# A change to a kernel

A Trainium2 kernel in raw Bass. Each change is traced through the code before it is run; then its result is given, and at the end why.

## The inputs

From the reference program:

~~~python
kernel_name = 'mk_decoder_preln_d2_seqx_r8_1dfb91'
~~~

The reference program's inputs, by name, type and shape:

~~~text
x: float32 [8, 128, 128]
ctx_1024: float32 [8, 128, 128]
mask_Bx1xSxS2_ik1: int32 [8, 1, 128, 128]
L0_attn_W_in: float32 [128, 128]
L0_attn_W_val: float32 [128, 128]
L0_attn_W_q: float32 [128, 128]
L0_attn_W_mix: float32 [4, 128]
L0_attn_W_rout: float32 [128, 128]
L0_attn_W_up: float32 [128, 128]
L0_attn_W_gate: float32 [128, 128]
L0_attn_W_down: float32 [128, 128]
L0_attn_logit_decay: float32 [4, 32]
L0_attn_initial_state: float32 [4, 32]
L0_xattn_Wq: float32 [128, 128]
L0_xattn_bq: float32 [128]
L0_xattn_Wk: float32 [128, 128]
L0_xattn_bk: float32 [128]
L0_xattn_Wv: float32 [128, 128]
L0_xattn_bv: float32 [128]
L0_xattn_Wo: float32 [128, 128]
L0_xattn_bo: float32 [128]
L0_ffn_router_w: float32 [16, 128]
L0_ffn_bias: float32 [16]
L0_ffn_gate_w: float32 [16, 128, 128]
L0_ffn_up_w: float32 [16, 128, 128]
L0_ffn_down_w: float32 [16, 128, 128]
L0_ffn_sh_gate_w: float32 [128, 256]
L0_ffn_sh_up_w: float32 [128, 256]
L0_ffn_sh_down_w: float32 [256, 128]
L1_attn_lt_w_in: float32 [384, 128]
L1_attn_lt_b_in: float32 [384]
L1_attn_lt_w_out: float32 [128, 128]
L1_attn_lt_b_out: float32 [128]
L1_attn_st_w_in: float32 [384, 128]
L1_attn_st_b_in: float32 [384]
L1_attn_st_w_out: float32 [128, 128]
L1_attn_st_b_out: float32 [128]
L1_attn_protos: float32 [8, 128]
L1_attn_fus_w: float32 [128, 256]
L1_attn_fus_b: float32 [128]
L1_ffn_centroids: float32 [8, 128]
L1_ffn_W1: float32 [8, 128, 512]
L1_ffn_b1: float32 [8, 512]
L1_ffn_W2: float32 [8, 512, 128]
L1_ffn_b2: float32 [8, 128]
~~~

## The kernel

This version passes the check below. Parts that the changes do not touch are left out, as marked.

~~~python
from contextlib import ExitStack
import concourse.bass as bass
from concourse import mybir
F32 = mybir.dt.float32
F16 = mybir.dt.float16
BF16 = mybir.dt.bfloat16
I32 = mybir.dt.int32
ALU = mybir.AluOpType
ACT = mybir.ActivationFunctionType
X = mybir.AxisListType.X
B, S, D = 8, 128, 128
H, HD = 16, 8
G, J = 4, 4
SLOT = 32
SPLIT_ROWS = 24
BITS = 6
MAX_SCALE = 256.0
BIG = float(2 ** 100)
# ... lines 19 to 25 left out
SEGS = 8
# ... lines 27 to 30 left out
        self.kind, self.i, self.n, self.norm = kind, i, n, norm
def one(ap):
    return ap.rearrange("p a n -> p (a n)")
def program(nc, A, out):
    ctx = ExitStack()
    with ctx:
        def sb(name, shape, dt=F32):
            return ctx.enter_context(nc.sbuf_tensor(name, shape, dt))
# ... lines 39 to 43 left out
        xn = sb("xn", [128, B, D])
        xnT_all = sb("xnT_all", [128, B * S])
        xnT = sb("xnT", [128, 2 * S])
# ... lines 47 to 52 left out
        ident_h = sb("ident_h", [128, 128], F16)
# ... lines 54 to 60 left out
        wb = sb("wb", [128, 6 * D])
        wd = sb("wd", [128, 10 * D + SEGS])
# ... lines 63 to 77 left out
        mix_rep = sb("mix_rep", [128, B, D])
        ctxT = sb("ctxT", [128, 2, 2, S])
        ctx_tok = sb("ctx_tok", [128, 2, 2, D])
        mask_in = sb("mask_in", [128, 2, 2, S], I32)
# ... lines 82 to 89 stand in the diff
        ones_pad = sb("ones_pad", [128, 160])
        qkT = sb("qkT", [128, 2, 8, S], F16)
        qmT = sb("qmT", [128, 2, G, S], F16)
# ... lines 93 to 98 stand in the diff
        longT = sb("longT", [128, 2, S])
        short = sb("short", [128, 2, D])
        shortT = sb("shortT", [128, 2, S])
        lone = sb("lone", [128, 2, 2])
        lone_x = sb("lone_x", [128, 2, D])
        seg_m = sb("seg_m", [128, 2, 4])
        seg_c = sb("seg_c", [128, 2, SEGS])
        onehot = sb("onehot", [128, 2, SEGS], F16)
        seg_cnt = sb("seg_cnt", [128, 2, SEGS])
        seg_code = sb("seg_code", [128, 2, 2 * BITS, SEGS])
        seg_bits = sb("seg_bits", [128, 2, 2 * BITS])
        masked = sb("masked", [128, 2, S])
        mask_any = sb("mask_any", [128, 2, 2])
        mask_b = sb("mask_b", [128, 2, 2, S], BF16)
        rstd_any = sb("rstd_any", [128, B])
        sg = sb("sg", [128, B, E0])
        sg_b = sb("sg_b", [128, B, E0])
        pairs = sb("pairs", [128, B * 4, 6])
        grp = sb("grp", [128, B, 4])
# ... lines 118 to 146 left out
        sc = [pb("sc0", 1024), pb("sc1", 1024)]
        bk4, bk5, bk6, bk7 = (pb(f"bk{n}", 512) for n in (4, 5, 6, 7))
        bk7h = bk7[:, :].bitcast(F16)
# ... lines 150 to 154 left out
        own = lambda a: a.rearrange("p (i c) -> p i c", c=40)[:, :, 0:HD]
        ld_x, ld_wa, ld_wb, ld_const = (sem(n) for n in ("ld_x", "ld_wa", "ld_wb", "ld_const"))
        ld_ctx_t, ld_ctx, ld_mask = ([sem(f"{n}_{k}") for k in "ab"] for n in ("ld_ctx_t", "ld_ctx", "ld_mask"))
# ... lines 158 to 162 left out
        ln_stats, ln_step, xn_done, xnT_ps, xnT_sb, x_done, x_end = (
            sem(n) for n in ("ln_stats", "ln_step", "xn_done", "xnT_ps", "xnT_sb", "x_done", "x_end"))
        (a_mix_ps, a_mix, a_mixT, a_sub, a_exp, a_proj, a_sig, a_silu, a_upd, a_scan, a_upg, a_qs, a_rs, a_read,
         a_out) = (
            sem("a_" + n) for n in ("mix_ps", "mix", "mixT", "sub", "exp", "proj", "sig", "silu", "upd", "scan",
                                    "upg", "qs", "rs", "read", "out"))
        qk_ps, v_ps, rope_m, rope_rd, qkv_sb, v_sb = (
            sem(n) for n in ("qk_ps", "v_ps", "rope_m", "rope_rd", "qkv_sb", "v_sb"))
        u_hi, u_lo, u_stack_ps, u_qkT, u_s, u_max, u_mhi, u_m, u_qm_ps, u_qmT = (
            sem("u_" + n) for n in ("hi", "lo", "stack_ps", "qkT", "s", "max", "mhi", "m", "qm_ps", "qmT"))
# ... lines 173 to 182 stand in the diff
        c_whi, c_wlo, c_gu, c_silu, c_act, c_ghi, c_glo, c_y, c_acc = (
            sem("c_" + n) for n in ("whi", "wlo", "gu", "silu", "act", "ghi", "glo", "y", "acc"))
        f_whi, f_wlo, f_h, f_gelu, f_hi_d, f_hi_a, f_lo, f_y, f_acc = (
            sem("f_" + n) for n in ("whi", "wlo", "h", "gelu", "hi_d", "hi_a", "lo", "y", "acc"))
        XN_B, XN_C, XN_D, XN_F = 8, 16, 24, 40
# ... lines 188 to 192 left out
        UNITS_D = 8
        KIND = {"cross": 0, "long": 0, "segment": 1, "given": 2}
        OUT_B = 4
        OUT_D = 6
        def cross(i):
            return Pair("cross", i, 2 * i, i)
        def long(j):
            return Pair("long", j, UNITS_D + 4 * j, j)
        def segment(j):
            return Pair("segment", j, UNITS_D + 2 + 4 * j, None)
        def given(j):
            return Pair("given", j, UNITS_D + 2 * B + 2 * j, B // 2 + j)
        def slot_of(p):
            return (4 if p.kind == "given" else 0) + 2 * (p.i % 2)
        def place(n):
# ... lines 208 to 215 stand in the diff
            return qkv[:, s, 0:D], qkv[:, s, D:2 * D], qkv[:, s, 2 * D:]
        def attention_b(stage):
# ... lines 218 to 222 left out
        def attention_de(stage):
# ... lines 224 to 226 left out
            at = lambda t: order[t] if 0 <= t < count else None
# ... lines 228 to 233 left out
        B_QK, B_V, B_O = 0, 512, 640
# ... lines 235 to 239 left out
        def _(sp):
# ... lines 241 to 288 left out
        def _(pool):
# ... lines 290 to 325 left out
            heads = lambda a: a.rearrange("p (h c) -> p h c", c=HD)
            def copy_values(p, s):
                n = p.n + s
                _, _, v = parts(p, s)
                if p.kind == "cross":
                    pool.wait_ge(v_sb, n + 1)
                elif p.kind == "given":
                    pool.wait_ge(ld_ctx[p.i % 2], 16 * (p.i // 2) + 16)
                else:
                    pool.wait_ge(qkv_sb, n + 1 - UNITS_D)
                if n >= 2:
                    pool.wait_ge(u_av, n - 1)
# ... lines 338 to 348 stand in the diff
            def finish_norm(nxt):
                at = slot_of(nxt)
                rsqrt((LN_B if nxt.kind == "cross" else LN_D) + nxt.norm, 2, at=at)
                if nxt.kind == "given":
                    pool.wait_ge(e_any, 3 * nxt.i + 3)
                    pool.tensor_tensor(rstd_any[:, at:at + 2], rstd[:, at:at + 2], mask_any[:, :, 1], ALU.mult)\
                        .then_inc(e_q, 1)
            def stage(r, p, q, nxt=None, late=None, ahead=None, last=None):
# ... lines 357 to 367 stand in the diff
                    weights1_low(0, 0)
                    weights1_low(1, 1)
# ... lines 370 to 376 stand in the diff
                pool.wait_ge(c_ghi, n + 1)
                pool.tensor_tensor(gated_lo[:, k % DEPTH, :], gated[:, k % DEPTH, :], gated_hi[:, k % DEPTH, :],
# ... lines 379 to 402 left out
        def _(act):
            def evac_xT(dst, src, count):
                act.wait_ge(xnT_ps, count)
                act.activation(dst, src, ACT.Copy).then_inc(xnT_sb, 1)
# ... lines 407 to 427 left out
            def weights_high(e, count, slot):
# ... lines 429 to 432 left out
                act.activation(w0_hi[:, slot, :], w0[:, slot, :], ACT.Copy).then_inc(c_whi, 1)
            def weights1_high(e, count, slot):
# ... lines 435 to 437 left out
                act.activation(w1_hi[:, slot, :], w1[:, slot, 0:1024], ACT.Copy).then_inc(f_whi, 1)
            for e in range(DEPTH):
                weights_high(e, 1, e)
            def exp(n, half):
                act.wait_ge(u_st, 2 * n + 2 - half)
                act.activation(probs[:, n % 2, half, :], sc[half][:, :], ACT.Exp, scale=HD ** -0.5).then_inc(u_exp, 1)
            def values_in(r, s):
# ... lines 445 to 451 stand in the diff
                act.activation(qkv[:, s, :], bk5[:, 0:384], ACT.Copy).then_inc(qkv_sb, 1)
            def stacks(n, s):
                act.wait_ge(u_stack_ps, n + 1)
                act.activation(qkT[:, s, :, :].rearrange("p a b -> p (a b)"), bk7h, ACT.Copy).then_inc(u_qkT, 1)
            def stacks_m(n, s):
                act.wait_ge(u_qm_ps, n + 1)
# ... lines 458 to 465 stand in the diff
                if r and r.kind == "cross":
                    values_in(r, 0)
                if late:
                    act.wait_ge(d_shT_ps, late.i + 1)
                    act.activation(shortT[:, :, :].rearrange("p s t -> p (s t)"), bk4[:, 0:256], ACT.Copy)\
# ... lines 471 to 494 stand in the diff
                    weights1_high(0, 1, 0)
                    weights1_high(1, 1, 1)
# ... lines 497 to 503 left out
            def gated_high(n, k):
                act.wait_ge(c_act, n + 1)
                act.activation(gated_hi[:, k % DEPTH, :], gated[:, k % DEPTH, :], ACT.Copy).then_inc(c_ghi, 1)
# ... lines 507 to 558 left out
        def _(pe):
# ... lines 560 to 564 left out
            def add_bias(dst, at, width):
                pe.matmul(dst, ones_h[:, :], bias[:, at:at + width], start=True, stop=True)
# ... lines 567 to 608 left out
            def stack_T(p, s):
                n = p.n + s
                pe.wait_ge(u_lo, n + 1)
                if n >= 2:
# ... lines 613 to 623 stand in the diff
                wide = dst.rearrange("p (g q) -> p g q", g=G)
                if swap:
                    pe.matmul(wide, mask, ident_b[:, :].unsqueeze(1).to_broadcast([128, G, S]), start=True, stop=True)
                else:
                    pe.matmul(wide, ident_b[:, :], mask.unsqueeze(1).to_broadcast([128, G, S]), start=True, stop=True)
            def heads(p, s, half, rows, stationary, moving, swap):
                mask = p.kind == "given"
                if mask:
                    for jj in range(2):
                        mask_pass(sc[half][:, jj * 512:(jj + 1) * 512], mask_b[:, p.i % 2, s, :], swap)
                for g in range(G):
                    for jj in range(2):
                        r = slice(32 * (2 * half + jj), 32 * (2 * half + jj) + rows)
                        mm = pe.matmul(sc[half][:, jj * 512 + g * 128:jj * 512 + (g + 1) * 128],
                                       stationary(r, g), moving(r, g), start=not mask, stop=True,
                                       skip_group_check=mask)
                return mm
            def scores(p, s, half):
                n = p.n + s
                rows = SPLIT_ROWS + BITS if p.kind == "segment" else SPLIT_ROWS
                pe.wait_ge(u_qkT, n + 1)
                if p.kind == "given":
                    pe.wait_ge(e_mask, p.i + 1)
                if half == 0 and n >= 2:
                    pe.wait_ge(u_exp, 2 * n - 2)
                if half == 1 and n >= 1:
                    pe.wait_ge(u_exp, 2 * n - 1)
                heads(p, s, half, rows, lambda r, g: qkT[r, s, g, :], lambda r, g: qkT[r, s, 4 + g, :],
                      False).then_inc(u_s, 1)
            def scores_T(q, s, half, more):
                n = q.n + s
                pe.wait_ge(u_qmT, n + 1)
                if half == 0 and more:
                    pe.wait_ge(u_max, 2 * n + 3)
# ... lines 658 to 669 stand in the diff
                for i in (2 * half + 1, 2 * half):
                    for g in range(G):
                        c = slice((i % 2 * G + g) * 128, (i % 2 * G + g + 1) * 128)
# ... lines 673 to 687 stand in the diff
                if half == 0:
                    mm.then_inc(u_av, 1)
            def normed(r):
                if r.kind == "cross":
                    if r.i:
                        pe.wait_ge(rope_rd, r.n)
                    transposes(bk5[:, 0:256], XN_B + r.n, 2, at=slot_of(r))
                else:
                    if r.i:
                        pe.wait_ge(qkv_sb, 4 * r.i)
                    transposes(bk5[:, 0:256], XN_D + 2 * r.norm, 2, at=slot_of(r))
            def inputs(r, s, q):
                if r.kind == "cross":
                    pe.wait_ge(ld_ctx_t[r.i % 2], 16 * (r.i // 2) + 16)
                    pe.wait_ge(xnT_sb, XT_B + r.i + 1)
                    if s == 1:
                        pe.wait_ge(rope_rd, r.n + 1)
                    context = ctxT[:, r.i % 2, s, :]
                    add_bias(bk5[:, :], B_QK, 512)
                    out_q = bk5[:, :].rearrange("p (a b c) -> p a b c", a=2, b=2)
                    for k, lhs in enumerate((xnT[:, s * S:(s + 1) * S], context)):
                        mm = pe.matmul(out_q[:, :, k, :], lhs,
# ... lines 710 to 722 stand in the diff
                    if s == 1 or r.kind == "segment":
                        pe.wait_ge(qkv_sb, r.n + s - UNITS_D)
# ... lines 725 to 747 stand in the diff
                        pe.wait_ge(x_end, q.i)
                    for s in range(2):
                        mm = pe.transpose(bk4[:, 256 + 128 * s:384 + 128 * s], aoT[:, 2, s, :], ident[:, :])
                    mm.then_inc(given_ps, 1)
                if q.kind == "cross":
                    pe.wait_ge(x_done, 2 + q.i)
                    for s in range(2):
                        dst = bk4[:, 256 + 128 * s:384 + 128 * s]
                        add_bias(dst, B_O, 128)
                        mm = pe.matmul(dst, aoT[:, 0, s, :], wb[:, 5 * D:], start=False, stop=True,
                                       skip_group_check=True)
                    mm.then_inc(o_ps, 1)
            def late_projections(late, r):
# ... lines 761 to 767 stand in the diff
                    dst = bk4[:, 256 + 128 * s:384 + 128 * s]
                    add_bias(dst, B_STO, 128)
                    mm = pe.matmul(dst, aoT[:, 1, s, :], wd[:, 7 * D:8 * D], start=False, stop=True,
                                   skip_group_check=True)
                mm.then_inc(d_short_ps, 1)
            def late_transposes(late):
                pe.wait_ge(d_short, late.i + 1)
                pe.wait_ge(d_long, late.i + 1)
                for s in range(2):
                    mm = pe.transpose(bk4[:, 128 * s:128 * s + 128], short[:, s, :], ident[:, :])
                mm.then_inc(d_shT_ps, 1)
            def late_fusion(late):
                pe.wait_ge(d_shT, late.i + 1)
                for s in range(2):
                    dst = bk4[:, 256 + 128 * s:384 + 128 * s]
                    add_bias(dst, B_FUS, 128)
                    pe.matmul(dst, longT[:, s, :], wd[:, 8 * D:9 * D], start=False, stop=False,
                              skip_group_check=True)
                    mm = pe.matmul(dst, shortT[:, s, :], wd[:, 9 * D:10 * D], start=False, stop=True,
# ... lines 787 to 840 stand in the diff
            pe.wait_ge(made, 4)
# ... lines 842 to 911 left out
            def mixed(n, k, first):
# ... lines 913 to 917 left out
                for b in range(HALF):
                    t = slice(b * 128, (b + 1) * 128)
                    dst = (bk4, bk5)[h][:, t]
                    for fc in range(FC1):
                        c = slice(512 + fc * 128, 512 + (fc + 1) * 128)
                        pe.matmul(dst, hid_hi[:, h, fc, t], w1_hi[:, slot, c], start=b == 0 and fc == 0, stop=False,
                                  skip_group_check=True)
                        pe.matmul(dst, hid_hi[:, h, fc, t], w1_lo[:, slot, c], start=False, stop=False,
                                  skip_group_check=True)
# ... lines 927 to 969 left out
        def _(dve):
# ... lines 971 to 1024 left out
            for h in range(2):
                t = slice(h * 512, (h + 1) * 512)
                dve.wait_ge(a_silu, h + 1)
                dve.tensor_tensor(cand[:, t], cand[:, t], wg[:, t], ALU.mult).then_inc(a_upd, 1)
            for h in range(2):
# ... lines 1030 to 1037 left out
                dve.tensor_tensor(wg[:, t], (bank_a, bank_b)[h], states[:, t], ALU.mult).then_inc(a_qs, 1)
                dve.wait_ge(a_proj, 9 + h)
                dve.wait_ge(a_silu, 3 + h)
                dve.tensor_tensor(local_gate[:, t], (bank_c, bank_d)[h], local_gate[:, t], ALU.mult).then_inc(a_upg, 1)
                dve.wait_ge(a_mixT, 1)
                dve.wait_ge(a_rs, h + 1)
                dve.tensor_tensor(states[:, t], (bk6, bk7)[h][:, :], wg[:, t], ALU.mult).then_inc(a_read, 1)
            for h in range(2):
                xs = x_all[:, HALF * h:HALF * (h + 1), :].rearrange("p b d -> p (b d)")
                dve.wait_ge(a_out, h + 1)
                dve.tensor_tensor(xs, (bk4, bk5)[h][:, :], xs, ALU.add).then_inc(x_done, 1)
                if h == 0:
# ... lines 1050 to 1072 stand in the diff
                dve.wait_ge(u_mhi, n + 1)
                dve.scalar_tensor_tensor(slots[:, :, :, top + 1], m, -1.0 / MAX_SCALE, slots[:, :, :, top],
                                         ALU.mult, ALU.subtract).then_inc(u_m, 1)
            def normalise(q, s):
# ... lines 1077 to 1084 left out
                dve.tensor_tensor(aoT[:, KIND[q.kind], s, :], AV, inv_sum[:, s, :], ALU.mult).then_inc(u_norm, 1)
            def rotate(p, s):
# ... lines 1087 to 1097 stand in the diff
                each = lambda a: a.unsqueeze(2).to_broadcast([128, 2, SEGS])
# ... lines 1099 to 1111 stand in the diff
                code = small[:, 24:].rearrange("p (c e) -> p c e", e=SEGS)
                for s in range(2):
# ... lines 1114 to 1146 stand in the diff
                if i:
                    dve.wait_ge(e_mask, i)
                dve.tensor_scalar(masked[:, :, :], mask_in[:, i % 2, :, :], 0, None, ALU.is_equal).then_inc(e_any, 1)
                dve.wait_ge(e_any, 3 * i + 1)
# ... lines 1151 to 1163 stand in the diff
                    dve.wait_ge(o_ps, q.i + 1)
                    dve.tensor_tensor(both(q.i), at, both(q.i), ALU.add).then_inc(x_done, 1)
                elif q.kind == "given":
                    dve.wait_ge(given_ps, q.i + 1)
                    dve.tensor_tensor(both(q.i), at, both(q.i), ALU.add).then_inc(x_end, 1)
                elif q.kind == "segment":
                    dve.wait_ge(o_ps, OUT_B + q.i + 1)
# ... lines 1171 to 1176 stand in the diff
                op.then_inc(d_short, 1)
            def low_part(ffn, h):
                t = slice(h * 512, (h + 1) * 512)
                dve.wait_ge(x_hi, X_HI[ffn] + h + 1)
# ... lines 1181 to 1200 stand in the diff
                    dve.wait_ge(x_done, OUT_D + nxt.i + 1)
                norm_stats(2 * nxt.i, 2, (LN_B if nxt.kind == "cross" else LN_D) + nxt.norm, at=slot_of(nxt))
            def stage(r, p, q, nxt=None, late=None, ahead=None, last=None):
                if p:
# ... lines 1205 to 1219 stand in the diff
                    if ahead == LN_C:
                        dve.wait_ge(x_done, 4)
# ... lines 1222 to 1227 left out
                    maxima(p, 1, 0)
                if late:
# ... lines 1230 to 1235 stand in the diff
                    norm_apply(0, 4, ahead, at=4)
                if nxt and late:
                    start_norm(nxt)
                if nxt:
                    at, scale = slot_of(nxt), rstd
                    if nxt.kind == "given":
# ... lines 1242 to 1257 stand in the diff
                    if last == LN_C:
                        dve.wait_ge(x_done, 5)
# ... lines 1260 to 1267 left out
            dve.wait_ge(x_done, 2 + B // 2)
# ... lines 1269 to 1276 left out
            def top(k, values, rest, width):
# ... lines 1278 to 1310 left out
            def route_groups():
                other = grp[:, :, :].unsqueeze(2).to_broadcast([128, B, 4, 4])
                own = grp[:, :, :].unsqueeze(3).to_broadcast([128, B, 4, 4])
# ... lines 1314 to 1467 left out
~~~

## The check

Each version is built for the chip and then run in the instruction-level simulator with its race detector on. The run must end, and the outputs must be finite and agree with the reference within bounds. A version can fail by a data race, a semaphore race, a deadlock, NaN or inf, wrong values, a read of memory that it has not written, or a refusal by the build. The simulator fills memory that was never written with NaN and refuses most reads of bytes that still belong to an earlier tile. The race detector takes semaphore waits and drains, with what follows from them, as order. Queue order serves between TensorE's matmuls and transposes, except in the row-tile case below; on another engine it does not order a compute instruction's write after an earlier compute instruction's read, whatever the distance. It also counts as data races, when nothing orders them, two engines on one PSUM bank and 32-partition quadrant, reads included; two matmuls from different row tiles of one tiling mode into one bank and quadrant; and two Pool instructions in which different Q7 cores both read or both write the same 16 partitions, the cores being counted from each operand's start partition. A wait on an engine's compute instruction covers its earlier compute instructions. Most reads of SBUF or PSUM bytes last written under another tensor's name are refused, padding included.

## Change 1, to the kernel above

~~~diff
--- before.py
+++ after.py
@@ -82,8 +82,6 @@
         qkv = sb("qkv", [128, 2, 3 * D])
         rope_c = sb("rope_c", [128, 2, 2 * D])
         rope_s = sb("rope_s", [128, 2, 2 * D])
-        q_stack = sb("q_stack", [128, 2, H * SLOT], F16)
-        k_stack = sb("k_stack", [128, 2, H * SLOT], F16)
         q_seg = sb("q_seg", [128, 2, H * SLOT], F16)
         k_seg = sb("k_seg", [128, 2, H * SLOT], F16)
         v_pad = sb("v_pad", [128, 2, G, 160])
@@ -93,6 +91,7 @@
         smax = sb("smax", [128, 2, H])
         probs = sb("probs", [128, 2, 2, 1024])
         p_hi = sb("p_hi", [128, 2, 2, 1024], F16)
+        q_stack, k_stack = (p_hi[:, k, :, :].rearrange("p h (n c) -> p (h n) c", c=H * SLOT) for k in range(2))
         p_lo = sb("p_lo", [128, 2, 2, 1024], F16)
         inv_sum = sb("inv_sum", [128, 2, S])
         aoT = sb("aoT", [128, 3, 2, S])
@@ -173,10 +172,10 @@
         u_st, u_exp, u_vpad, u_av, u_rsum, u_norm = (
             sem("u_" + n) for n in ("st", "exp", "vpad", "av", "rsum", "norm"))
         o_ps, given_ps = (sem(n) for n in ("o_ps", "given_ps"))
-        (d_seg_ps, d_onehot, d_bits_m, d_bits, d_cnt_ps, d_long, d_short_ps, d_lx, d_short, d_shT_ps,
+        (d_seg_ps, d_onehot, d_bits_m, d_bits, d_cnt_ps, d_long, d_short_ps, d_lx, d_alone, d_short, d_shT_ps,
          d_shT, e_mask, e_q, e_any) = (
             sem(n) for n in ("d_seg_ps", "d_onehot", "d_bits_m", "d_bits", "d_cnt_ps", "d_long",
-                             "d_short_ps", "d_lx", "d_short", "d_shT_ps", "d_shT", "e_mask", "e_q", "e_any"))
+                             "d_short_ps", "d_lx", "d_alone", "d_short", "d_shT_ps", "d_shT", "e_mask", "e_q", "e_any"))
         r_ps, r_low, r_exp, r_gates, gT_ps, gT_sb, b2_ps, chained = (
             sem(n) for n in ("r_ps", "r_low", "r_exp", "r_gates", "gT_ps", "gT_sb", "b2_ps", "chained"))
         x_hi, x_lo = sem("x_hi"), sem("x_lo")
@@ -208,8 +207,11 @@
             return (n % 2, n // 2) if n < 4 else (n // 2, n % 2)
         def last_of_half(n):
             return max((m for m in range(n) if place(m)[1] == place(n)[1]), default=None)
-        def stacks_of(p):
-            return (q_seg, k_seg, SPLIT_ROWS + BITS) if p.kind == "segment" else (q_stack, k_stack, SPLIT_ROWS)
+        def stacks_of(p, s):
+            if p.kind == "segment":
+                return q_seg[:, s, :], k_seg[:, s, :], SPLIT_ROWS + BITS
+            at = 2 * (p.i % 2) + s
+            return q_stack[:, at, :], k_stack[:, at, :], SPLIT_ROWS
         def parts(p, s):
             if p.kind == "given":
                 return xn[:, slot_of(p) + s, :], ctx_tok[:, p.i % 2, s, :], ctx_tok[:, p.i % 2, s, :]
@@ -338,11 +340,57 @@
                 pool.sem_inc(wait_held_p, 1)
                 pool.tensor_copy(v_pad[:, s, :, :].rearrange("p g (i c) -> p g i c", c=40)[:, :, :, 0:HD],
                                  v.rearrange("p (g i c) -> p g i c", g=G, c=HD)).then_inc(u_vpad, 1)
+            def split_high(p, s):
+                n = p.n + s
+                q, k, _ = parts(p, s)
+                q_all, k_all, _ = stacks_of(p, s)
+                qs = q_all.rearrange("p (h a c) -> p h a c", a=4, c=HD)
+                ks = k_all.rearrange("p (h a c) -> p h a c", a=4, c=HD)
+                twice = lambda a: heads(a).unsqueeze(2).to_broadcast([128, H, 2, HD])
+                if p.kind == "cross":
+                    pool.wait_ge(rope_rd, n + 1)
+                    pool.tensor_tensor(qkv[:, s, 0:2 * D], rope_c[:, s, :], rope_s[:, s, :], ALU.add).then_inc(rope_m, 1)
+                    pool.wait_ge(rope_m, n + 1)
+                elif p.kind == "given":
+                    pool.wait_ge(ld_ctx[p.i % 2], 16 * (p.i // 2) + 16)
+                    pool.wait_ge(xn_done, XN_D + 2 * p.norm + s + 1)
+                else:
+                    pool.wait_ge(qkv_sb, n + 1 - UNITS_D)
+                if n >= 4:
+                    pool.wait_ge(u_qm_ps, n - 3)
+                pool.tensor_copy(qs[:, :, 0:2, :], twice(q))
+                pool.tensor_copy(ks[:, :, 0:3:2, :], twice(k)).then_inc(u_hi, 1)
+            def segment_rows(p):
+                pool.wait_ge(d_bits_m, p.i + 1)
+                for k, stack in enumerate((q_seg, k_seg)):
+                    for s in range(2):
+                        row = stack[:, s, :].rearrange("p (h c) -> p h c", c=SLOT)[:, :, SPLIT_ROWS:SPLIT_ROWS + BITS]
+                        op = pool.tensor_copy(row, seg_bits[:, s:s + 1, k * BITS:(k + 1) * BITS]
+                                             .to_broadcast([128, H, BITS]))
+                op.then_inc(d_bits, 1)
+            def alone(p):
+                i = p.i
+                pool.wait_ge(d_lx, 7 * i + 7)
+                if i:
+                    pool.wait_ge(d_short, i)
+                pool.tensor_scalar(lone[:, :, 0], seg_m[:, :, 2], 1.0, None, ALU.is_equal)
+                pool.tensor_scalar(lone[:, :, 1], seg_m[:, :, 2], 1.0, None, ALU.is_gt).then_inc(d_alone, 1)
+                pool.wait_ge(d_alone, 2 * i + 1)
+                for s in range(2):
+                    op = pool.tensor_scalar(lone_x[:, s, :], xn[:, slot_of(p) + s, :], lone[:, s, 0:1], None, ALU.mult)
+                op.then_inc(d_alone, 1)
+            def inputs_given(p):
+                i = p.i
+                pool.wait_ge(e_any, 3 * i + 3)
+                for s in range(2):
+                    op = pool.tensor_scalar(mask_b[:, i % 2, s, :], masked[:, s, :], mask_any[:, s, 1:2], -BIG, ALU.mult,
+                                            ALU.mult)
+                op.then_inc(e_mask, 1)
             def split_low(r, s):
-                q_all, k_all, _ = stacks_of(r)
+                q_all, k_all, _ = stacks_of(r, s)
                 qq, kk, _ = parts(r, s)
-                qs = q_all[:, s, :].rearrange("p (h c) -> p h c", c=SLOT)
-                ks = k_all[:, s, :].rearrange("p (h c) -> p h c", c=SLOT)
+                qs = q_all.rearrange("p (h c) -> p h c", c=SLOT)
+                ks = k_all.rearrange("p (h c) -> p h c", c=SLOT)
                 pool.wait_ge(u_hi, r.n + s + 1)
                 pool.tensor_tensor(qs[:, :, 16:24], heads(qq), qs[:, :, 0:8], ALU.subtract)
                 pool.tensor_tensor(ks[:, :, 8:16], heads(kk), ks[:, :, 0:8], ALU.subtract).then_inc(u_lo, 1)
@@ -357,11 +405,16 @@
                 if p:
                     copy_values(p, 0)
                 if r:
+                    if r.kind == "segment":
+                        segment_rows(r)
+                    split_high(r, 0)
                     split_low(r, 0)
                 if nxt and not late:
                     finish_norm(nxt)
                 if p:
                     copy_values(p, 1)
+                if r and r.kind == "given":
+                    inputs_given(r)
                 if ahead:
                     rsqrt(ahead, 4, at=4)
                 if ahead == LN_F:
@@ -370,7 +423,10 @@
                 if nxt and late:
                     finish_norm(nxt)
                 if r:
+                    split_high(r, 1)
                     split_low(r, 1)
+                if r and r.kind == "segment":
+                    alone(r)
             rsqrt(LN_B, 2)
             attention_b(stage)
             def gated_low(n, k):
@@ -445,7 +501,7 @@
                 if r.n >= 2:
                     act.wait_ge(u_vpad, r.n - 1 + s)
                 act.wait_ge(v_ps, r.n + s + 1)
-                act.activation(qkv[:, s, 2 * D:], bk6[:, 384:512], ACT.Copy).then_inc(v_sb, 1)
+                act.activation(qkv[:, s, 2 * D:], bk4[:, 0:128], ACT.Copy).then_inc(v_sb, 1)
             def inputs(r, s):
                 act.wait_ge(u_vpad, r.n - 1 + s)
                 act.wait_ge(qk_ps, r.n + s + 1)
@@ -458,8 +514,13 @@
                 act.activation(qmT[:, s, :, :].rearrange("p a b -> p (a b)"), bk7h[:, 0:512], ACT.Copy)\
                    .then_inc(u_qmT, 1)
             def stage(r, p, q, nxt=None, late=None, ahead=None, last=None):
+                own = r and r.kind in ("long", "segment")
                 if r and r.kind in ("cross", "long"):
                     evac_xT(xnT[:, :], bk5[:, 0:256], (XT_B if r.kind == "cross" else XT_D) + r.i + 1)
+                if q:
+                    stacks_m(q.n + 1, 1)
+                if own:
+                    inputs(r, 0)
                 if q:
                     exp(q.n + 1, 1)
                     exp(q.n + 1, 0)
@@ -471,24 +532,20 @@
                        .then_inc(d_shT, 1)
                 if p:
                     stacks(p.n + 1, 1)
-                if r and r.kind in ("long", "segment"):
-                    inputs(r, 0)
-                if p:
                     stacks_m(p.n, 0)
+                if own:
+                    inputs(r, 1)
+                if p:
                     exp(p.n, 1)
                     exp(p.n, 0)
+                if r and r.kind == "cross":
+                    values_in(r, 1)
                 if r:
-                    if r.kind == "cross":
-                        values_in(r, 1)
                     stacks(r.n, 0)
-                    if r.kind in ("long", "segment"):
-                        inputs(r, 1)
                 if q and q.kind == "segment":
                     act.wait_ge(d_short_ps, q.i + 1)
                     act.activation(longT[:, :, :].rearrange("p s t -> p (s t)"), bk4[:, 0:256], ACT.Identity,
                                    bias=lt_bo[:, 0:1]).then_inc(d_long, 1)
-                if p:
-                    stacks_m(p.n + 1, 1)
                 if ahead:
                     evac_parts(ahead, 0)
                 if ahead == LN_F:
@@ -613,11 +670,11 @@
                     pe.wait_ge(u_qmT, n - 1)
                 if s == 0 and p.kind == "segment":
                     pe.wait_ge(d_bits, p.i + 1)
-                q_all, k_all, _ = stacks_of(p)
+                q_all, k_all, _ = stacks_of(p, s)
                 for g in range(G):
-                    pe.transpose(bk7h[:, g * 128:(g + 1) * 128], q_all[:, s, g * 128:(g + 1) * 128], ident_h[:, :])
+                    pe.transpose(bk7h[:, g * 128:(g + 1) * 128], q_all[:, g * 128:(g + 1) * 128], ident_h[:, :])
                 for g in range(G):
-                    mm = pe.transpose(bk7h[:, 512 + g * 128:640 + g * 128], k_all[:, s, g * 128:(g + 1) * 128],
+                    mm = pe.transpose(bk7h[:, 512 + g * 128:640 + g * 128], k_all[:, g * 128:(g + 1) * 128],
                                       ident_h[:, :])
                 mm.then_inc(u_stack_ps, 1)
             def mask_pass(dst, mask, swap):
@@ -658,12 +715,12 @@
                 heads(q, s, half, SLOT, lambda r, g: qkT[r, s, 4 + g, :], lambda r, g: qmT[r, s, g, :],
                       True).then_inc(u_st, 1)
             def stack_maxima(p, s, following):
-                n, q_all = p.n + s, stacks_of(p)[0]
+                n, q_all = p.n + s, stacks_of(p, s)[0]
                 pe.wait_ge(u_m, n + 1)
                 if following:
                     pe.wait_ge(u_qkT, n + 2)
                 for g in range(G):
-                    mm = pe.transpose(bk7h[:, g * 128:(g + 1) * 128], q_all[:, s, g * 128:(g + 1) * 128],
+                    mm = pe.transpose(bk7h[:, g * 128:(g + 1) * 128], q_all[:, g * 128:(g + 1) * 128],
                                       ident_h[:, :])
                 mm.then_inc(u_qm_ps, 1)
             def products(s, half, dst, table):
@@ -673,15 +730,13 @@
                         mm = pe.matmul(dst[32 * g:32 * g + 32, :], table(g, 32 * i), probs[:, s, half, c],
                                        start=dst is AV and i == J - 1, stop=i == 0, skip_group_check=True)
                 return mm
-            def values(n, s, half, r):
+            def values(n, s, half):
                 own_v = lambda g, at: v_pad[:, s, g, at:at + 32]
                 own_one = lambda g, at: ones_pad[:, at:at + 32]
                 if half == 1:
                     pe.wait_ge(u_vpad, n + 1)
                     if n >= 1:
                         pe.wait_ge(u_norm, n)
-                    if r and r.kind == "cross":
-                        pe.wait_ge(v_sb, r.n + 2 - s)
                 pe.wait_ge(u_exp, 2 * n + 2 - half)
                 products(s, half, AV, own_v)
                 mm = products(s, half, SUMS, own_one)
@@ -710,13 +765,6 @@
                                        wb[:, 2 * k * D:2 * (k + 1) * D].rearrange("p (a c) -> p a c", a=2),
                                        start=False, stop=True, skip_group_check=True)
                     mm.then_inc(qk_ps, 1)
-                    if s == 1:
-                        pe.wait_ge(v_sb, r.n + 1)
-                    if q:
-                        pe.wait_ge(u_norm, q.n + 1 + s)
-                    add_bias(bk6[:, 384:512], B_V, 128)
-                    pe.matmul(bk6[:, 384:512], context, wb[:, 4 * D:5 * D], start=False, stop=True,
-                              skip_group_check=True).then_inc(v_ps, 1)
                 elif r.kind in ("long", "segment"):
                     at, bias = (0, B_LT) if r.kind == "long" else (3, B_ST)
                     pe.wait_ge(xnT_sb, XT_D + r.i + 1)
@@ -725,23 +773,33 @@
                     add_bias(bk5[:, 0:384], bias, 384)
                     pe.matmul(bk5[:, 0:384], xnT[:, s * S:(s + 1) * S], wd[:, at * D:(at + 3) * D],
                               start=False, stop=True, skip_group_check=True).then_inc(qk_ps, 1)
-                    if s == 1 and r.kind == "long":
-                        if r.i >= 1:
-                            pe.wait_ge(d_lx, 9 * r.i - 3)
-                        if r.i >= 2:
-                            pe.wait_ge(x_done, OUT_D + r.i - 1)
-                        for k in range(2):
-                            mm = pe.matmul(bk4[:, 384 + 8 * k:392 + 8 * k], xnT[:, k * S:(k + 1) * S], wd[:, 10 * D:],
-                                           start=True, stop=True)
-                        mm.then_inc(d_seg_ps, 1)
+            def values_of(r, s, q):
+                if s == 1:
+                    pe.wait_ge(v_sb, r.n + 1)
+                elif q:
+                    pe.wait_ge(x_done, 2 + q.i)
+                add_bias(bk4[:, 0:128], B_V, 128)
+                pe.matmul(bk4[:, 0:128], ctxT[:, r.i % 2, s, :], wb[:, 4 * D:5 * D], start=False, stop=True,
+                          skip_group_check=True).then_inc(v_ps, 1)
+            def logits_of_segments(r):
+                if r.i >= 1:
+                    pe.wait_ge(d_lx, 7 * r.i - 1)
+                if r.i >= 2:
+                    pe.wait_ge(x_done, OUT_D + r.i - 1)
+                for k in range(2):
+                    mm = pe.matmul(bk4[:, 384 + 8 * k:392 + 8 * k], xnT[:, k * S:(k + 1) * S], wd[:, 10 * D:],
+                                   start=True, stop=True)
+                mm.then_inc(d_seg_ps, 1)
             def segments(r):
                 pe.wait_ge(d_onehot, r.i + 1)
                 for s in range(2):
                     mm = pe.matmul(bk4[:, 400 + 8 * s:408 + 8 * s], ones_f[:, :], onehot[:, s, :],
                                    start=True, stop=True)
                 mm.then_inc(d_cnt_ps, 1)
-            def outputs(q):
+            def outputs(q, r):
                 pe.wait_ge(u_norm, q.n + 2)
+                if r and r.kind == "cross":
+                    pe.wait_ge(v_sb, r.n + 2)
                 if q.kind == "given":
                     pe.wait_ge(x_done, OUT_D + B // 2)
                     if q.i:
@@ -761,7 +819,7 @@
                 pe.wait_ge(u_norm, late.n + 2)
                 pe.wait_ge(x_done, OUT_D + late.i)
                 if r.kind == "segment":
-                    pe.wait_ge(d_lx, 9 * r.i + 6)
+                    pe.wait_ge(d_lx, 7 * r.i + 6)
                 pe.matmul(bk4[:, 0:256], wd[:, 6 * D:7 * D], aoT[:, 0, :, :].rearrange("p s t -> p (s t)"),
                           start=True, stop=True)
                 for s in range(2):
@@ -787,54 +845,62 @@
                                    skip_group_check=True)
                 mm.then_inc(o_ps, 1)
             def stage(r, p, q, nxt=None, late=None, ahead=None, last=None):
+                plain = not r or r.kind == "given"
+                if q and plain:
+                    stack_maxima(q, 1, p)
                 if p:
                     scores(p, 0, 0)
                 if r and r.kind in ("cross", "long"):
                     normed(r)
+                if q and not plain:
+                    stack_maxima(q, 1, p)
+                if not plain:
+                    inputs(r, 0, q)
                 if q:
                     scores_T(q, 1, 1, p)
+                    scores_T(q, 1, 0, p)
                 if p:
                     stack_T(p, 1)
                 if late:
                     late_transposes(late)
-                if r and r.kind != "cross":
-                    inputs(r, 0, q)
-                if q:
-                    scores_T(q, 1, 0, p)
                 if p:
                     scores(p, 0, 1)
                 if r and r.kind == "cross":
-                    inputs(r, 0, q)
+                    values_of(r, 0, q)
                 if r and r.kind == "segment":
                     segments(r)
                 if q:
-                    values(q.n + 1, 1, 1, r)
-                    values(q.n + 1, 1, 0, r)
-                if p:
-                    stack_maxima(p, 0, True)
+                    values(q.n + 1, 1, 1)
+                    values(q.n + 1, 1, 0)
                 if late:
                     late_fusion(late)
+                if p and plain:
+                    stack_maxima(p, 0, True)
                 if p:
                     scores(p, 1, 0)
+                if p and not plain:
+                    stack_maxima(p, 0, True)
+                if not plain:
+                    inputs(r, 1, q)
+                if p:
                     scores_T(p, 0, 1, True)
+                    scores_T(p, 0, 0, True)
                 if r:
                     stack_T(r, 0)
-                    if r.kind != "cross":
-                        inputs(r, 1, q)
-                if p:
-                    scores_T(p, 0, 0, True)
+                if p:
                     scores(p, 1, 1)
                 if r and r.kind == "cross":
-                    inputs(r, 1, q)
-                if p:
-                    values(p.n, 0, 1, r)
+                    values_of(r, 1, q)
+                if r and r.kind == "long":
+                    logits_of_segments(r)
+                if p:
+                    values(p.n, 0, 1)
                 if q and q.kind == "segment":
                     late_projections(q, r)
                 elif q and q.kind != "long":
-                    outputs(q)
-                if p:
-                    values(p.n, 0, 0, r)
-                    stack_maxima(p, 1, r)
+                    outputs(q, r)
+                if p:
+                    values(p.n, 0, 0)
                 if ahead:
                     transposes(bk5[:, :], XN_OF[ahead], 4, at=4)
             pe.wait_ge(ready, 4)
@@ -1050,23 +1116,14 @@
                     dve.wait_ge(x_done, 1)
                     norm_stats(0, 2, LN_B)
             dve.wait_ge(x_done, 2)
-            heads_of = lambda a: a.rearrange("p (h c) -> p h c", c=HD)
-            def split_high(p, s):
-                q, k, _ = parts(p, s)
-                q_all, k_all, _ = stacks_of(p)
-                qs = q_all[:, s, :].rearrange("p (h a c) -> p h a c", a=4, c=HD)
-                ks = k_all[:, s, :].rearrange("p (h a c) -> p h a c", a=4, c=HD)
-                twice = lambda a: heads_of(a).unsqueeze(2).to_broadcast([128, H, 2, HD])
-                dve.tensor_copy(qs[:, :, 0:2, :], twice(q))
-                dve.tensor_copy(ks[:, :, 0:3:2, :], twice(k)).then_inc(u_hi, 1)
             def maxima(p, s, half):
-                n, (q_all, _, top) = p.n + s, stacks_of(p)
+                n, (q_all, _, top) = p.n + s, stacks_of(p, s)
                 dve.wait_ge(u_s, 2 * n + half + 1)
                 dve.tensor_reduce(smax[:, s, 8 * half:8 * half + 8],
                                   sc[half][:, :].rearrange("p (h k) -> p h k", k=S), X, ALU.max).then_inc(u_max, 1)
                 if half == 0:
                     return
-                slots = q_all[:, s, :].rearrange("p (g j c) -> p g j c", g=G, c=SLOT)
+                slots = q_all.rearrange("p (g j c) -> p g j c", g=G, c=SLOT)
                 m = smax[:, s, :].rearrange("p (j g) -> p g j", j=J)
                 dve.wait_ge(u_max, 2 * n + 2)
                 dve.tensor_scalar(slots[:, :, :, top], m, -1.0 / MAX_SCALE, None, ALU.mult).then_inc(u_mhi, 1)
@@ -1087,11 +1144,9 @@
                 n = p.n + s
                 dve.wait_ge(qk_ps, n + 1)
                 if n >= 2:
-                    dve.wait_ge(u_lo, n - 1)
+                    dve.wait_ge(rope_m, n - 1)
                 dve.tensor_tensor(rope_c[:, s, :], bk5[:, 0:256], rope[:, 0:256], ALU.mult)
                 dve.tensor_tensor(rope_s[:, s, :], bk5[:, 256:512], rope[:, 256:512], ALU.mult).then_inc(rope_rd, 1)
-                dve.wait_ge(rope_rd, n + 1)
-                dve.tensor_tensor(qkv[:, s, 0:2 * D], rope_c[:, s, :], rope_s[:, s, :], ALU.add).then_inc(rope_m, 1)
             def inputs_segment(p):
                 i = p.i
                 logits = bk4[:, 384:400].rearrange("p (s e) -> p s e", s=2)
@@ -1099,13 +1154,13 @@
                 falling = small[:, 0:SEGS].unsqueeze(1).to_broadcast([128, 2, SEGS])
                 dve.wait_ge(d_seg_ps, i + 1)
                 dve.tensor_reduce(seg_m[:, :, 0], logits, X, ALU.max).then_inc(d_lx, 1)
-                dve.wait_ge(d_lx, 9 * i + 1)
+                dve.wait_ge(d_lx, 7 * i + 1)
                 dve.tensor_tensor(seg_c[:, :, :], logits, each(seg_m[:, :, 0]), ALU.is_equal).then_inc(d_lx, 1)
-                dve.wait_ge(d_lx, 9 * i + 2)
+                dve.wait_ge(d_lx, 7 * i + 2)
                 dve.tensor_tensor(seg_c[:, :, :], seg_c[:, :, :], falling, ALU.mult).then_inc(d_lx, 1)
-                dve.wait_ge(d_lx, 9 * i + 3)
+                dve.wait_ge(d_lx, 7 * i + 3)
                 dve.tensor_reduce(seg_m[:, :, 1], seg_c[:, :, :], X, ALU.max).then_inc(d_lx, 1)
-                dve.wait_ge(d_lx, 9 * i + 4)
+                dve.wait_ge(d_lx, 7 * i + 4)
                 dve.tensor_tensor(onehot[:, :, :], seg_c[:, :, :], each(seg_m[:, :, 1]), ALU.is_equal)\
                    .then_inc(d_onehot, 1)
                 dve.wait_ge(d_onehot, i + 1)
@@ -1114,33 +1169,18 @@
                     op = dve.tensor_tensor(seg_code[:, s, :, :], code,
                                            onehot[:, s:s + 1, :].to_broadcast([128, 2 * BITS, SEGS]), ALU.mult)
                 op.then_inc(d_lx, 1)
-                dve.wait_ge(d_lx, 9 * i + 5)
+                dve.wait_ge(d_lx, 7 * i + 5)
                 dve.tensor_reduce(seg_bits[:, :, :].rearrange("p s c -> p (s c)"),
                                   seg_code[:, :, :, :].rearrange("p s c e -> p (s c) e"), X, ALU.add).then_inc(d_bits_m, 1)
-            def segment_rows(p):
-                dve.wait_ge(d_bits_m, p.i + 1)
-                for k, stack in enumerate((q_seg, k_seg)):
-                    for s in range(2):
-                        row = stack[:, s, :].rearrange("p (h c) -> p h c", c=SLOT)[:, :, SPLIT_ROWS:SPLIT_ROWS + BITS]
-                        op = dve.tensor_copy(row, seg_bits[:, s:s + 1, k * BITS:(k + 1) * BITS]
-                                             .to_broadcast([128, H, BITS]))
-                op.then_inc(d_bits, 1)
             def counts(p):
                 i = p.i
                 in_each = bk4[:, 400:416].rearrange("p (s e) -> p s e", s=2)
                 dve.wait_ge(d_cnt_ps, i + 1)
+                if i:
+                    dve.wait_ge(d_alone, 2 * i - 1)
                 dve.tensor_tensor(seg_cnt[:, :, :], in_each, onehot[:, :, :], ALU.mult).then_inc(d_lx, 1)
-                dve.wait_ge(d_lx, 9 * i + 6)
+                dve.wait_ge(d_lx, 7 * i + 6)
                 dve.tensor_reduce(seg_m[:, :, 2], seg_cnt[:, :, :], X, ALU.add).then_inc(d_lx, 1)
-            def alone(p):
-                i = p.i
-                dve.wait_ge(d_lx, 9 * i + 7)
-                dve.tensor_scalar(lone[:, :, 0], seg_m[:, :, 2], 1.0, None, ALU.is_equal)
-                dve.tensor_scalar(lone[:, :, 1], seg_m[:, :, 2], 1.0, None, ALU.not_equal).then_inc(d_lx, 1)
-                dve.wait_ge(d_lx, 9 * i + 8)
-                for s in range(2):
-                    op = dve.tensor_scalar(lone_x[:, s, :], xn[:, slot_of(p) + s, :], lone[:, s, 0:1], None, ALU.mult)
-                op.then_inc(d_lx, 1)
             def masks_given(p):
                 i = p.i
                 dve.wait_ge(ld_mask[i % 2], 16 * (i // 2) + 16)
@@ -1151,13 +1191,6 @@
                 dve.tensor_reduce(mask_any[:, :, 0], masked[:, :, :], X, ALU.min).then_inc(e_any, 1)
                 dve.wait_ge(e_any, 3 * i + 2)
                 dve.tensor_scalar(mask_any[:, :, 1], mask_any[:, :, 0], 0.0, None, ALU.is_equal).then_inc(e_any, 1)
-            def inputs_given(p):
-                i = p.i
-                dve.wait_ge(e_any, 3 * i + 3)
-                for s in range(2):
-                    op = dve.tensor_scalar(mask_b[:, i % 2, s, :], masked[:, s, :], mask_any[:, s, 1:2], -BIG, ALU.mult,
-                                           ALU.mult)
-                op.then_inc(e_mask, 1)
             def outputs(q):
                 at = bk4[:, 256:512].rearrange("p (s d) -> p s d", s=2)
                 if q.kind == "cross":
@@ -1171,6 +1204,7 @@
                     dve.tensor_tensor(both(q.i), at, both(q.i), ALU.add).then_inc(x_done, 1)
             def short_rows(q):
                 dve.wait_ge(d_long, q.i + 1)
+                dve.wait_ge(d_alone, 2 * q.i + 2)
                 for s in range(2):
                     op = dve.scalar_tensor_tensor(short[:, s, :], bk4[:, 256 + 128 * s:384 + 128 * s],
                                                   lone[:, s, 1:2], lone_x[:, s, :], ALU.mult, ALU.add)
@@ -1181,20 +1215,6 @@
                 dve.tensor_tensor(xT_lo[:, t], xnT_all[:, t], xT_hi[:, t], ALU.subtract).then_inc(x_lo, 1)
             def both(i):
                 return x_all[:, 2 * i:2 * i + 2, :]
-            def inputs_high(r, s):
-                n = r.n + s
-                if r.kind == "cross":
-                    rotate(r, s)
-                    dve.wait_ge(rope_m, n + 1)
-                elif r.kind == "given":
-                    dve.wait_ge(ld_ctx[r.i % 2], 16 * (r.i // 2) + 16)
-                    dve.wait_ge(xn_done, XN_D + 2 * r.norm + s + 1)
-                else:
-                    dve.wait_ge(qkv_sb, n + 1 - UNITS_D)
-                if n >= 2:
-                    back = 2 if r.kind == "cross" or r.kind == "given" and r.i or n < UNITS_D + 2 else 4
-                    dve.wait_ge(u_qm_ps, n - back + 1)
-                split_high(r, s)
             def start_norm(nxt):
                 if nxt.kind == "given":
                     masks_given(nxt)
@@ -1205,15 +1225,12 @@
                     maxima(p, 0, 0)
                 if q:
                     normalise(q, 0)
+                if r and r.kind == "cross":
+                    rotate(r, 0)
                 if p:
                     maxima(p, 0, 1)
-                if r:
-                    inputs_high(r, 0)
                 if r and r.kind == "segment":
-                    segment_rows(r)
                     counts(r)
-                if r and r.kind == "given":
-                    inputs_given(r)
                 if nxt and not late:
                     start_norm(nxt)
                 if ahead:
@@ -1230,6 +1247,8 @@
                     outputs(late)
                 if q:
                     normalise(q, 1)
+                if r and r.kind == "cross":
+                    rotate(r, 1)
                 if p:
                     maxima(p, 1, 1)
                 if ahead:
@@ -1242,16 +1261,10 @@
                         dve.wait_ge(e_q, nxt.i + 1)
                         scale = rstd_any
                     norm_apply(2 * nxt.i, 2, (LN_B if nxt.kind == "cross" else LN_D) + nxt.norm, at=at, scale=scale)
-                if r:
-                    inputs_high(r, 1)
                 if r and r.kind == "long":
                     inputs_segment(segment(r.i))
                 if q and q.kind == "segment":
                     short_rows(q)
-                if r and r.kind == "segment":
-                    if q:
-                        dve.wait_ge(d_short, q.i + 1)
-                    alone(r)
                 if q and q.kind in ("cross", "given"):
                     outputs(q)
                 if last:
~~~

### Trace

**Step 1. The hunks, in order.**
- `q_stack`/`k_stack` become views of `p_hi`, four 512-column F16 slots each.
- `d_alone` is a new semaphore.
- `stacks_of(p, s)` picks slot `2 * (p.i % 2) + s`, or `q_seg[:, s, :]`/`k_seg[:, s, :]` for segments.
- Pool gains `split_high` (with the rope add into `qkv`), `segment_rows`, `alone` and `inputs_given`, and its stage order changes.
- ScalarE reads V from `bk4[:, 0:128]` instead of `bk6`, and its `stacks_m` and `inputs` move.
- TensorE splits out `values_of` and `logits_of_segments`. `stack_maxima(q, 1, p)` moves from the end of one stage to the head of the next.
- VectorE loses the moved work. `d_lx` counts 7 per segment, `rotate` waits on `rope_m`, and `short_rows` waits on `d_alone`.

**Step 2. Views.** `p_hi[:, k]` is [128, 2, 1024] F16, regrouped as [128, 4, 512]: strides 1024 and 512 merge. The bytes keep the name `p_hi`. Initialisation of columns 24 to 31 and other uses of `p_hi` are left out, so nothing is concluded from them.

**Step 3. Are the shared-stack slots free when rewritten?** `split_high` waits `u_qm_ps >= n - 3`, which covers unit n-4. Cross 2 (n=4,5) reuses cross 0 (0,1). Long 0 (8,9) reuses cross 2 (4,5). Given 0 (24) reuses long 2 (16). Each old unit is at most n-4, and `u_qm_ps` rises in unit order, so these writes follow TensorE's last reads.

**Step 4. The rope add on Pool.** It overwrites `qkv[:, s, 0:2 * D]`, which Pool's own `split_low(n-2)` read, and Pool queue order does not count for that. For s=0, TensorE passed `stack_T` of unit n-2 (`u_lo >= n-1`) before `inputs(r, 0)`. Its `qk_ps` reaches VectorE, whose `rope_rd` Pool awaits. For s=1, `stack_T(p, 1)` precedes `inputs(r, 1)`. The chain holds. `rope_c` is guarded by `rope_m >= n - 1`.

**Step 5. `bk4` for V.** The Trainium skill's PSUM page treats two engines on one bank and quadrant as a collision even at different columns. `outputs(q, r)` waits `v_sb >= r.n + 2`, so ScalarE has left the bank. `values_of(r, 0, q)` waits `x_done >= 2 + q.i`, so VectorE has left it too. Without q, at cross 1, `scores(p, 0, 0)` waits `u_qkT >= 1`, and ScalarE's `stacks(r.n, 0)` follows `values_in(r, 1)`. The bank is clear.

**Step 6. `d_lx` and `d_alone`.** Increments per segment: maximum, equality, product, second maximum, codes (5), then two in `counts` (7). Thus `7 * r.i - 1` is 7(i-1)+6, the previous count read, and `7 * i + 7` follows the sum. `d_alone` rises by 2. `counts` needs `2 * i - 1`, the first half of the previous `alone`, and `short_rows` needs `2 * q.i + 2`. `alone` waits for `d_short >= i`, given by the previous segment's `short_rows`, which of `d_alone` needs only the previous `alone`'s increments: no cycle. A row's own segment counts at least 1, so `is_gt` equals `not_equal`.

**Step 7. Deadlock along one stage.** TensorE runs `stack_maxima(q, 1)`, whose `u_m` came in the preceding VectorE stage. ScalarE then runs `stacks_m(q.n + 1, 1)` and `inputs(r, 0)`, needing `u_vpad` from Pool's opening `copy_values(p, 0)`. `inputs(r, 1)` needs `copy_values(p, 1)`, hence `u_av` from `values(q.n + 1, ...)`, issued earlier on TensorE. `rotate(r, 0)` precedes `maxima(p, 0, 1)` and its matmul is already issued. No loop appears.

**Step 8. `inputs_given`.** Does it overwrite `mask_b[:, i % 2]` under `scores_T(q, 1, ...)` of given i-2? It follows `copy_values(p, 1)`, which waits `u_av >= p.n`, meaning unit q.n+1's products, issued after those reads. Ordered.

**Step 9. `seg_bits`.** VectorE rewrites it for segment i after `d_seg_ps`. TensorE's `stack_T` of segment i-1 waited `d_bits` before that, so Pool's reads are done.

**Step 10. `segment_rows` against the moved `stack_maxima`.** Unit numbers give long j = 8+4j and segment j = 10+4j, alternating. Take r = segment 1 (n=14,15), p = long 1 (12,13), q = segment 0 (10,11).

TensorE in this stage: `scores(p, 0, 0)`, then `stack_maxima(q, 1, p)` for unit 11. It transposes `q_all[:, g * 128:(g + 1) * 128]` with `q_all = q_seg[:, 1, :]`, all 512 columns, and increments `u_qm_ps` to 12.

Pool in this stage: `copy_values(p, 0)`, then `segment_rows(r)`, before `split_high(r, 0)`. `segment_rows` writes `stack[:, s, :]...[:, :, SPLIT_ROWS:SPLIT_ROWS + BITS]` for both s. So columns 24 to 29 of every 32-column slot of `q_seg[:, 1, :]` are rewritten, the very bytes unit 11's transpose reads.

**Step 11. Does any wait put that write after that read?**
- `pool.wait_ge(d_bits_m, p.i + 1)` is `d_bits_m >= 2`. VectorE raises it at the end of stage long 1, after `d_seg_ps`, from TensorE's `logits_of_segments`, issued before the next stage's `stack_maxima`.
- `copy_values(p, 0)` waits `qkv_sb >= 5` and `u_av >= 11`. The latter is unit 10's products, `values(p.n, 0, 0)`, still in the stage before.
- `split_high(r, 0)` comes later, and its wait `u_qm_ps >= 11` covers only unit 10. `split_high(r, 1)` waits for 12, the one needed, but later still.
- Earlier Pool waits on `u_qm_ps` in stage long 1 ask for at most 10.

Nothing reaches unit 11's transpose. In the old code that transpose closed the stage before.

**Step 12. The reverse order.** `stack_maxima` waits `u_m >= 12` and `u_qkT >= 13`. `u_qkT` 13 comes from `stacks(r.n, 0)` of long 1, after `u_lo` of unit 12, which predates `segment_rows`. So the read is not placed after the write either. `k_seg` is safe: only `stack_T` reads its bit rows, at the latest in the stage before, ahead of `d_seg_ps`.

**Step 13. Weighing.** The unordered pair is Pool's write of `q_seg[:, 1, :]` columns 24 to 29 for segment j against TensorE's transpose for segment j-1, from j=1. The missing order follows from the printed waits, whatever the timing. If the write wins, the bit rows in `qmT` would also be wrong, but the detector would meet the race itself. The other places examined close, left-out initialisation aside. The forecast is a data race.

Verdict before the run: it fails with a data race (chance of passing: 6 in 100).

### Result

The version failed with a data race.

~~~text
PsumBankConflict: PSUM bank conflict (core 0): PE WRITE(sc0) and the earlier DVE READ(sc0) both use PSUM bank 0, partitions 0-31, and nothing orders them: the earlier instruction is DVE instruction #78 and engine PE is only synchronized with DVE instructions through #77.
Prior Instruction I-6529 : DVE TensorReduce wait:S[u_s]>=1 out=[dt.float32@smax_set:[[32, 128], [1, 8]]] in=[dt.float32@sc0_set:[[1024, 128], [128, 8], [1, 128]]] op=AluOpType.max axis=AxisListType.X  update:S[u_max]++1
Current Instruction I-1768 :  PE Matmult wait:S[u_qkT]>=2 out=[dt.float32@sc0_set:[[1024, 128], [1, 128]]] in=[dt.float16@qkT_set+1536:[[2048, 24], [1, 128]], dt.float16@qkT_set+1024:[[2048, 24], [1, 128]]] start_tensor_calc=True stop_tensor_calc=True tile_size=(32, 128) tile_position=(0, 0) 
~~~

## Trying a fix

PE instruction I-1768, waiting `u_qkT` >= 2, is `scores(p, 1, 0)` for unit 1. It writes `sc0`, which DVE instruction #78 (`maxima(p, 0, 0)`, waiting `u_s` >= 1) may still read; PE is synchronized only through #77. Moving `stack_maxima(p, 0, True)` behind these scores removed the covering `u_m` wait. Without q, no `scores_T` waits `u_max`; unit 9 has the same gap. `scores` must wait `u_max >= 2 * n - 1`, the previous unit's half 0; waiting there keeps the new order.

Step 11's gap needs `u_qm_ps >= p.n - 2` in `segment_rows`. `finish_norm(nxt)` also precedes `inputs_given(r)`, although `masks_given(nxt)` needs its `e_mask`: likely a deadlock at given 2, as `nxt` is chosen in left-out lines. Moving `inputs_given` forward requires a `u_st` wait protecting `mask_b`.

~~~diff
--- before.py
+++ after.py
@@ -363,4 +363,5 @@
             def segment_rows(p):
                 pool.wait_ge(d_bits_m, p.i + 1)
+                pool.wait_ge(u_qm_ps, p.n - 2)
                 for k, stack in enumerate((q_seg, k_seg)):
                     for s in range(2):
@@ -383,4 +384,5 @@
                 i = p.i
                 pool.wait_ge(e_any, 3 * i + 3)
+                pool.wait_ge(u_st, 2 * p.n - 4)
                 for s in range(2):
                     op = pool.tensor_scalar(mask_b[:, i % 2, s, :], masked[:, s, :], mask_any[:, s, 1:2], -BIG, ALU.mult,
@@ -410,10 +412,10 @@
                     split_high(r, 0)
                     split_low(r, 0)
+                if r and r.kind == "given":
+                    inputs_given(r)
                 if nxt and not late:
                     finish_norm(nxt)
                 if p:
                     copy_values(p, 1)
-                if r and r.kind == "given":
-                    inputs_given(r)
                 if ahead:
                     rsqrt(ahead, 4, at=4)
@@ -702,4 +704,6 @@
                 if p.kind == "given":
                     pe.wait_ge(e_mask, p.i + 1)
+                if half == 0 and s == 1:
+                    pe.wait_ge(u_max, 2 * n - 1)
                 if half == 0 and n >= 2:
                     pe.wait_ge(u_exp, 2 * n - 2)
~~~

`u_max` reaches 2n-1 after the preceding unit's first maximum, whose scores are already issued, so the new PE wait cannot form a loop. `u_qm_ps >= p.n - 2` covers units 11, 15 and 19 before their bit rows change. `u_st >= 2 * p.n - 4` covers both transposed halves of unit q.n+1, which need no later Pool work. The main remaining risk is in left-out lines: initialisation or another use of `p_hi`, and the loads' waits. Chance of passing: 70 in 100.

The patched version passed the check.

The pass bears out that the `u_max` wait supplies the missing order; it tested no hunk alone, and the patched version was not run on a chip. The patch cures the fault. It gives up the freedom of `scores(p, 1, 0)` to overtake `maxima(p, 0, 0)` without q, and the change's place for `inputs_given`. That move guesses at the left-out choice of `nxt`, so the run does not prove the deadlock. At segment 0 the `u_qm_ps` wait protects no earlier segment's read, and at given 0 and 1 the `u_st` wait protects no earlier read of `mask_b`.

## Why change 1 failed

The deciding rule is in the Trainium skill's PSUM page: two engines may not use one bank and quadrant at the same time, and software must order them. Before the change `stack_maxima(p, 0, True)` gave that order, since its `u_m` wait follows both maxima of the unit. On a chip, overlap raises `PSUM_COLLISION` with wrong reads, and an early write would give maxima of the wrong scores. Harm is possible there; not run.

The trace in hindsight. The forecast of a data race was right, but for another pair: the message concerns `sc0`, not `q_seg`. Step 1 records only the move of `stack_maxima(q, 1, p)`; the move of `stack_maxima(p, 0, True)` behind `scores(p, 1, 0)` was never traced. Steps 10 to 12 recount correctly (12 needed, 11 covered), given the left-out stage order. The patched version waits for 12 at segment 1, so it lacks that race; no run reported the race by itself.

Step 7, "No loop appears", is false if `nxt` is the pair after r, a choice made in left-out lines. At r = given 1, where `late` would be absent, Pool's `finish_norm(nxt)` would await an `e_any` that depends on `inputs_given(r)`, later on Pool. The failing version was stopped by the bank conflict, so no run shows this deadlock. Under the same condition step 13's "The other places examined close" is false too, since step 7 is one of those places. It says nothing of the scores, which were not examined.

To carry over. When a block holding a wait moves past a PSUM write on the same engine, recheck which other engine last read or wrote that bank and quadrant, in the first pipeline stage above all, where count guards such as `n >= 2` are off and the oldest pair is absent.
